# A change to a kernel

A Trainium2 kernel in raw Bass. Each change is traced through the code before it is run; then its result is given, and at the end why.

## The inputs

From the reference program:

~~~python
kernel_name = 'mk_adaln_attn_ffn_d1_seqx_r4_61bf44'
~~~

The reference program's inputs, by name, type and shape:

~~~text
x: float32 [32, 64, 256]
itok_B_0_7: int32 [32]
itok_B_0_8: int32 [32]
L0_cond_weight: float32 [8, 256, 256]
L0_cond_bias: float32 [8, 256]
L0_attn_Wq: float32 [256, 256]
L0_attn_bq: float32 [256]
L0_attn_Wk: float32 [256, 256]
L0_attn_bk: float32 [256]
L0_attn_Wv: float32 [256, 256]
L0_attn_bv: float32 [256]
L0_attn_Wo: float32 [256, 256]
L0_attn_bo: float32 [256]
L0_attn_alpha: float32 [16, 5]
L0_attn_phi: float32 [16, 5]
L0_attn_temperature: float32 [1]
L0_attn_gamma: float32 [256]
L0_attn_beta: float32 [256]
L0_cond2_W1: float32 [10, 256, 64]
L0_cond2_b1: float32 [10, 64]
L0_cond2_W2: float32 [10, 64, 256]
L0_cond2_b2: float32 [10, 256]
L0_cond2_gamma: float32 [10, 256]
L0_cond2_beta: float32 [10, 256]
L0_ffn_wf: float32 [256, 256]
L0_ffn_uf: float32 [256, 256]
L0_ffn_bf: float32 [256]
L0_ffn_wi: float32 [256, 256]
L0_ffn_ui: float32 [256, 256]
L0_ffn_bi: float32 [256]
L0_ffn_wc: float32 [256, 256]
L0_ffn_uc: float32 [256, 256]
L0_ffn_bc: float32 [256]
L0_ffn_wo: float32 [256, 256]
L0_ffn_uo: float32 [256, 256]
L0_ffn_bo: float32 [256]
L0_ffn_in_c: float32 [256]
~~~

## The kernel

This version passes the check below. Parts that the changes do not touch are left out, as marked.

~~~python
import math
from contextlib import ExitStack
import concourse.bass as bass
from concourse import mybir
P = 128
F32 = mybir.dt.float32
I32 = mybir.dt.int32
ALU = mybir.AluOpType
ACT = mybir.ActivationFunctionType
B, L, D = 32, 64, 256
KC = D // P
H, HD = 16, 16
SIZES = (4, 8, 8, 8, 4)
NG = len(SIZES)
FIRST = [sum(SIZES[:g]) for g in range(NG + 1)]
GROUP = [g for g in range(NG) for _ in range(SIZES[g])]
GB = max(SIZES)
NT = GB * L
HC = H // KC
NP = H // 2
PC = NP // KC
QB = GB // 2
PB = 4
NQ = B // PB
NR = PB * L
SLOTS = 3
HV = HD + 1
TB = 2
A = 64
NF = 5
FREQS = (31.0, 37.0, 41.0, 43.0, 47.0)
NSUB, NLANG = 8, 10
EPS_LN, EPS_W = 1e-5, 1e-10
GATES = 3
WC_COLS = KC * D + KC
WA_COLS = KC * A + 2 * KC
W2_COLS = D + 1
TURN_BITS = 20
TURN = float(1 << TURN_BITS)
PI_LOW = 3.1415925
ROUND = 1.5 * 2.0 ** 23
TWO_PI_HI = 6.28125
TWO_PI_LO = 2 * math.pi - TWO_PI_HI
C_BQ, C_BK = 0, 2
C_TEMP = 4
C_ALPHA = 5
C_PHI = C_ALPHA + NP * NF
C_COLS = C_PHI + NP * NF
GCOLS = GATES * P
ON_ACT = [2, 2, 3, 3, 3, 4, 3, 4, 3, 4, 3, 4, 3, 4, 3, 4, 3, 4, 3, 4, 3, 4, 3, 4, 3, 4, 3, 4, 3, 3, 3, 2]
ACT_BEFORE = [sum(ON_ACT[:n]) for n in range(B + 1)]
SCORE_AT = [NP * L * (GB - SIZES[0])] + [0] * (NG - 1)
UCOLS = NP * L
SCORES_FIRST = [True] + [False] * (NG - 1)
BIAS_BY_DVE = ()
BY_PE = (0, 1, 2, 6, 7)
BY_DVE = (3, 4, 5)
TAIL = (0, 3, 1, 4, 2, 5, 6, 7)
def pairs_of(n):
    per = NP // SIZES[GROUP[n]]
    k = n - FIRST[GROUP[n]]
    return range(k * per, (k + 1) * per)
def unit_at(n):
    g = GROUP[n]
    return SCORE_AT[g] + (n - FIRST[g]) * UCOLS
def score_tiles(g, c):
    return FIRST[g] + c * SIZES[g] // 2
def tiles_for(n):
    g = GROUP[n]
    c, k = divmod(pairs_of(n)[-1], PC)
    return score_tiles(g, c) + SIZES[g] // 2 - 1 + k // 2
def last_unit_in(lo, hi, g):
    return max((m + 1 for m in range(FIRST[g]) if unit_at(m) < hi and unit_at(m) + UCOLS > lo), default=0)
def wait(eng, sem, value):
    if value > 0:
        eng.wait_ge(sem, value)
def build(nc, x_in, xt_in, ids_in, small_in, cond_in, down_in, up_in, up_b_in, rows_in, bo_in, wq_in, wk_in, wv_in, bv_in, wo_in,
          gate_w_in, gate_u_in, gate_b_in, c0_in, c0t_in, wout_in, uout_in, eye_in, out):
    with ExitStack() as ctx:
        def sb(name, shape, dt=F32):
            return ctx.enter_context(nc.sbuf_tensor(name, shape, dt))
        def pb(name, shape, dt=F32):
            return ctx.enter_context(nc.psum_tensor(name, shape, dt))
        def sem(name):
            return ctx.enter_context(nc.semaphore(name))
# ... lines 86 to 98 left out
        gate_w = sb("gate_w", [P, KC, 2, GCOLS])
        gate_u = sb("gate_u", [P, KC, 2, GCOLS])
        gate_b = sb("gate_b", [P, GCOLS])
        wout = sb("wout", [P, KC, D])
        uout = sb("uout", [P, KC, D])
# ... lines 104 to 112 left out
        qT = sb("qT", [P, KC, NT])
        kT = sb("kT", [P, KC, NT])
        qm = sb("qm", [P, GB, 2, 2, L])
# ... lines 116 to 137 left out
        cst = sb("cst", [P, P])
        cT = sb("cT", [P, KC, L])
# ... lines 140 to 148 left out
        small_s, ids_s, eye_s, qk_s, attention_s, rest_s = sem("small_in"), sem("ids_in"), sem("eye_in"), sem("qk_in"), sem("attention_in"), sem("rest_in")
        setup_pool, setup_dve, setup_link = sem("setup_pool"), sem("setup_dve"), sem("setup_link")
        scaled, centred = sem("scaled"), sem("centred")
# ... lines 152 to 154 left out
        q_done, q_ready, qm_loaded = sem("q_done"), sem("q_ready"), sem("qm_loaded")
        k_done, k_ready, v_done, v_ready = sem("k_done"), sem("k_ready"), sem("v_done"), sem("v_ready")
        s_done, s_copied = sem("s_done"), sem("s_copied")
# ... lines 158 to 165 left out
        row_centred, bias_added, mask_part, mask_ready, qm_dve, qm_act = sem("row_centred"), sem("bias_added"), sem("mask_part"), sem("mask_ready"), sem("qm_dve"), sem("qm_act")
# ... lines 167 to 175 left out
        rest_consts = ((rows, rows_in), (wout, wout_in), (gate_w, gate_w_in), (gate_u, gate_u_in), (gate_b, gate_b_in), (cst, c0_in),
                       (cT, c0t_in), (uout, uout_in))
        block = ctx.enter_context(nc.Block())
        def scal(col):
            return small[:, col:col + 1]
        def halves(j):
            return ((u * L, 2 * j + u) for u in range(2))
        def unit(n):
            return sc[:, unit_at(n):unit_at(n) + UCOLS]
        def pair_in(n, p):
            w = SIZES[GROUP[n]] * L
            lo = (p - pairs_of(n)[0]) * w
            return slice(lo, lo + w)
        def part(q):
            return slice(2 * q, 2 * q + 2)
        def chunks(q):
            return pr[:, q % 2, :].rearrange("p (c n) -> p c n", c=KC)
        def tiles(q):
            return pr[:, q % 2, :].rearrange("p (u d) -> p u d", d=D)
        banks = {0: pf[:, 0, :], 1: pf[:, 1, :], 2: pav[:, :], 6: pr[:, 0, :], 7: pr[:, 1, :]}
        def flat(ap):
            return ap.rearrange("p u d -> p (u d)")
        @block.sync
        def _(sp):
            def load_x(g):
                wait(sp, y_ready, g)
                n = SIZES[g] * L
                sp.dma_start(xg[:, :, 0:n], x_in[:, :, FIRST[g] * L:FIRST[g] * L + n]).then_inc(x_loaded, 16)
            def load_cond(g, j):
                wait(sp, y_ready, g)
                for b in (2 * j, 2 * j + 1):
                    s = sp.value_load(ids[0:1, FIRST[g] + b:FIRST[g] + b + 1], min_val=0, max_val=NSUB - 1)
                    sp.dma_start(wc[:, b, :], cond_in[bass.ds(s, 1)].rearrange("a p n -> p (a n)")).then_inc(wc_loaded[j], 16)
            def load_rest(q):
                s2 = q % 2
                wait(sp, z_ready, q - 1)
                sp.dma_start(xt[:, s2], xt_in[part(q)].rearrange("u p d -> p u d")).then_inc(xt_loaded[s2], 16)
                for b in range(PB):
                    half = slice(b % 2 * L, b % 2 * L + L)
                    s = sp.value_load(ids[0:1, B + q * PB + b:B + q * PB + b + 1], min_val=0, max_val=NLANG - 1)
                    sp.dma_start(wa[:, s2, b, :], down_in[bass.ds(s, 1)].rearrange("a p n -> p (a n)")).then_inc(rest_loaded[s2], 16)
                    sp.dma_start(w2[half, s2, b // 2, :], up_in[bass.ds(s, 1)].rearrange("a p n -> p (a n)")).then_inc(rest_loaded[s2], 16)
                    sp.dma_start(b2[half, s2, b // 2, :], up_b_in[bass.ds(s, 1)].rearrange("a p n -> p (a n)")).then_inc(rest_loaded[s2], 16)
            def spread_q(g, c):
                sp.wait_ge(q_ready, g * KC + c + 1)
                wait(sp, s_done, score_tiles(g, c) // 2)
                for h in range(HC):
                    r = slice(HD * h, HD * h + HD)
                    sp.dma_start(qm[r, 0:SIZES[g], h % 2, h % 4 // 2, :],
                                 qT[r, c, 0:SIZES[g] * L].rearrange("p (b n) -> p b n", n=L)).then_inc(qm_loaded, 16)
            def load_attention_consts():
                for dst, src in attention_consts:
                    sp.dma_start(dst[:], src).then_inc(attention_s, 16)
            def load_rest_consts():
                for dst, src in rest_consts:
                    sp.dma_start(dst[:], src).then_inc(rest_s, 16)
            def store(k):
                q = TAIL[k]
                sp.wait_ge(tail_out, k + 1)
                sp.dma_start(out[part(q)].rearrange("u p d -> p u d"), go[:, part(q)]).then_inc(stored, 16)
# ... lines 236 to 239 left out
            sp.wait_ge(ids_s, 16)
            load_cond(0, 0)
            sp.dma_start(wq[:], wq_in).then_inc(qk_s, 16)
            sp.dma_start(wk[:], wk_in).then_inc(qk_s, 16)
            load_attention_consts()
            load_rest_consts()
            spread_q(0, 1)
            load_x(1)
            load_cond(1, 0)
            load_cond(1, 1)
            load_cond(1, 2)
            load_cond(1, 3)
            load_rest(0)
# ... lines 253 to 290 left out
        def _(pool):
            def rooted(dst, src, sem):
                pool.tensor_scalar(dst, src, EPS_LN, None, ALU.add).then_inc(pool_link, 1)
                links[0] += 1
                pool.wait_ge(pool_link, links[0])
                pool.tensor_tensor(dst, dst, mhalf[:, :], ALU.pow).then_inc(sem, 1)
            def deviation_out(q):
                pool.wait_ge(sq_ready, q + 1)
                rooted(rs[:, q % 2, :], var[:, q % 2, :], std_ready)
            def deviation_adapted(q):
                pool.wait_ge(stat_ready, q + 1)
                rooted(rs2[:, q % 2, :], mv[:, q % 2, :, 1:2].rearrange("p j o -> p (j o)"), dev_ready)
            links = [0]
            pool.memset(qm[:], 0.0).then_inc(setup_pool, 1)
            pool.memset(ones[:, :], 1.0).then_inc(setup_pool, 1)
            pool.memset(vz[:], 0.0).then_inc(setup_pool, 1)
            pool.wait_ge(setup_pool, 3)
            for u in range(2):
                pool.memset(vz[u * L:(u + 1) * L, :, :, u, HD:HV].rearrange("p b k o -> p (b k) o"), 1.0).then_inc(setup_pool, 1)
            pool.wait_ge(setup_pool, 5)
            pool.memset(mhalf[:, :], -0.5).then_inc(setup_pool, 1)
            pool.wait_ge(setup_pool, 6)
            deviation_out(0)
            deviation_adapted(0)
            deviation_out(1)
            deviation_adapted(1)
            deviation_out(2)
            deviation_adapted(2)
            deviation_out(3)
            deviation_adapted(3)
            deviation_out(4)
# ... lines 322 to 329 left out
        def _(pe):
            def project(dst, w, src, oc, n, sem):
                for kc in range(KC):
                    mm = pe.matmul(dst[:, 0:n], w[:, kc, oc * P:(oc + 1) * P], src[:, kc, 0:n],
                                   start=(kc == 0), stop=(kc == KC - 1))
                mm.then_inc(sem, 1)
            def turn(dst, src, nj, sem):
                for c in range(KC):
                    for j in range(nj):
                        mm = pe.transpose(dst[:, c, j * P:(j + 1) * P], src[:, j, c * P:(c + 1) * P], eye[:, :])
                mm.then_inc(sem, 1)
            def condition(q, h):
                g = GROUP[q * PB]
                j = 2 * q - FIRST[g] // 2 + h
                if j == 0:
                    pe.wait_ge(x_loaded, g * 16 + 16)
                    wait(pe, s_copied, FIRST[g])
                pe.wait_ge(wc_loaded[j], 32 * sum(SIZES[k] > 2 * j for k in range(g + 1)))
                for kc in range(KC):
                    for row, b in halves(j):
                        mm = pe.matmul(pft[row:row + L, j, :], xg[:, kc, b * L:(b + 1) * L], wc[:, b, kc * D:(kc + 1) * D],
                                       start=(kc == 0), stop=(kc == KC - 1))
                mm.then_inc(cond_done, 1)
            def turn_tokens(g):
                pe.wait_ge(tok_ready, FIRST[g + 1] // PB)
                turn(pf, ytok, SIZES[g] // 2, ty_done)
            def queries(g, c):
                pe.wait_ge(y_ready, g + 1)
                if g == 0:
                    pe.wait_ge(qk_s, 32)
                wait(pe, q_ready, g * KC + c)
                if c == 1 and SCORES_FIRST[g]:
                    pe.wait_ge(s_copied, FIRST[g] + SIZES[g] // 2)
                project(pf[:, 0, :], wq, yT, c, SIZES[g] * L, q_done)
            def keys(g, c):
                pe.wait_ge(y_ready, g + 1)
                wait(pe, k_ready, g * KC + c)
                project(pf[:, 1, :], wk, yT, c, SIZES[g] * L, k_done)
            def values(q, h):
                g = GROUP[q * PB]
                if q == 0 and h == 0:
                    pe.wait_ge(attention_s, 16 * len(attention_consts))
                    pe.wait_ge(setup_pool, 5)
                pe.wait_ge(s_copied, FIRST[g] + SIZES[g] // 2)
                pe.wait_ge(k_ready, g * KC + KC)
                pvw = pf[:].rearrange("p c (b n) -> p (c b) n", n=P)
                for b in range(q * PB - FIRST[g] + 2 * h, q * PB - FIRST[g] + 2 * h + 2):
                    for kc in range(KC):
                        for u in range(2):
                            mm = pe.matmul(pvw[u * L:(u + 1) * L, b, :], yT[:, kc, b * L:(b + 1) * L], wv[:, kc, u, :],
                                           start=(kc == 0), stop=(kc == KC - 1))
                mm.then_inc(v_done, 1)
            def scores(m):
                g = GROUP[2 * m]
                c, h = divmod(m - FIRST[g] // 2, SIZES[g] // 4)
                if 2 * m == FIRST[g]:
                    pe.wait_ge(k_ready, g * KC + (1 if SCORES_FIRST[g] else KC))
                if c == 1 and h == 0:
                    pe.wait_ge(v_ready, g + 1)
                if h == 0:
                    if m == 0:
                        pe.wait_ge(qm_dve, 1)
                        pe.wait_ge(qm_act, 1)
                    wait(pe, qm_loaded, (g * KC + c) * 16 * HC)
                wait(pe, s_copied, 2 * m)
                for k in range(PB):
                    b = h * PB + k
                    for u in range(2):
                        for r in range(2):
                            mm = pe.matmul(pf[u * L:(u + 1) * L, r, k * P:(k + 1) * P], kT[r * L:(r + 1) * L, c, b * L:(b + 1) * L],
                                           qm[r * L:(r + 1) * L, b, u, :, :], start=True, stop=True)
                mm.then_inc(s_done, 1)
            def weighted(n):
                g = GROUP[n]
                nb, fill = SIZES[g], 2 * NP // SIZES[g]
                pe.wait_ge(w_ready, n + 1)
                if n == FIRST[g]:
                    pe.wait_ge(v_ready, g + 1)
                if n % 2 == 0:
                    wait(pe, att_ready, n // 2)
                for p in pairs_of(n):
                    at = unit(n)[:, pair_in(n, p)]
                    for b in range(nb):
                        r = slice(b % 2 * L, b % 2 * L + L)
                        col = (b // 2 * fill + p % fill) * 2 * HV
                        mm = pe.matmul(pav[r, col:col + 2 * HV], at[:, b * L:(b + 1) * L], vz[:, b, p, :, :].rearrange("p u d -> p (u d)"),
                                       start=True, stop=True)
                mm.then_inc(pv_done, 1)
            def turned(q):
                g = GROUP[q * PB]
                pe.wait_ge(att_ready, FIRST[g + 1] // 2)
                wait(pe, go_kept, q - 1)
                j = 2 * q - FIRST[g] // 2
                turn(chunks(q), atq[:, j:j + 2], 2, at_done)
            def output_projection(q, j):
                pe.wait_ge(at_ready, q + 1)
                if q == 0:
                    pe.wait_ge(centred, 1)
                own = q in BIAS_BY_DVE
                if j == 0 and not own:
                    pe.matmul(pr[:, q % 2, :], ones[:, :], bo[:, :], start=True, stop=True)
                for kc in range(KC):
                    mm = pe.matmul(tiles(q)[:, j, :], stage[:, q % 2, kc, j * P:(j + 1) * P], wo[:, kc, :],
                                   start=(own and j == 0 and kc == 0), stop=(kc == KC - 1), skip_group_check=True)
                mm.then_inc(o_done, 1)
            def turn_residual(q):
                pe.wait_ge(x1_ready, q + 1)
                turn(chunks(q), x1[:, part(q)], 2, rt_done)
            def adapter_down(q):
                pe.wait_ge(rt_ready, q + 1)
                pe.wait_ge(rest_loaded[q % 2], (q // 2 + 1) * 48 * PB)
                for j in range(2):
                    for kc in range(KC):
                        for row, b in halves(j):
                            mm = pe.matmul(pr[row:row + L, q % 2, j * L:(j + 1) * L], wa[:, q % 2, b, kc * A:(kc + 1) * A],
                                           stage[:, q % 2, kc, b * L:(b + 1) * L], start=(kc == 0), stop=(kc == KC - 1))
                mm.then_inc(down_done, 1)
            def adapter_up(q):
                pe.wait_ge(h_ready, q + 1)
                for j in range(2):
                    for row, b in halves(j):
                        mm = pe.matmul(tiles(q)[row:row + L, j, :], hT[row:row + A, q % 2, j, :], w2[row:row + A, q % 2, j, 0:D],
                                       start=True, stop=True)
                mm.then_inc(up_done, 1)
            def turn_normed(q):
                pe.wait_ge(n_ready, q + 1)
                norm = stage[:, q % 2].rearrange("p c (u d) -> p (c u) d", d=D)
                turn(chunks(q), norm, 2, nt_done)
            def input_gates(n, kc):
                q, t = n // PB, n % PB
                if t == 0:
                    pe.wait_ge(z_ready, q + 1)
                if n == 0:
                    pe.wait_ge(scaled, 2)
                pe.wait_ge(bias_set, n + 1)
                for u in range(2):
                    pe.matmul(pg[n % 2][u * L:(u + 1) * L, 0:GCOLS], zT[:, q % 2, kc, t * L:(t + 1) * L], gate_w[:, kc, u, :],
                              start=False, stop=(kc == KC - 1), skip_group_check=True)
            def state_gates(n):
                wait(pe, ct_ready, n)
                for kc in range(KC):
                    for u in range(2):
                        mm = pe.matmul(pg[n % 2][u * L:(u + 1) * L, 0:GCOLS], cT[:, kc, :], gate_u[:, kc, u, :],
                                       start=False, stop=(kc == KC - 1), skip_group_check=True)
                mm.then_inc(gate_done, 1)
            def state_turned(n):
                pe.wait_ge(c_ready, n + 1)
                pe.transpose(pct[:, :], cst[:, :], eye[:, :]).then_inc(ct_done, 1)
            def output_part(q, j):
                pe.wait_ge(z_ready, q + 1)
                for kc in range(KC):
                    mm = pe.matmul(tiles(q)[:, j, :], zT[:, q % 2, kc, j * P:(j + 1) * P], wout[:, kc, :],
                                   start=(kc == 0 and j == 0), stop=(kc == KC - 1), skip_group_check=True)
                if j == 1:
                    mm.then_inc(go_done, 1)
            def output_kept(q, j):
                pe.wait_ge(go_kept, q + 1)
                pe.wait_ge(s_copied, B)
                if q == 2:
                    pe.wait_ge(att_ready, B // 2)
                pe.matmul(banks[q][:, j * D:(j + 1) * D], eye[:, :], go[:, 2 * q + j, :], start=(j == 0), stop=True, skip_group_check=True)
            def state_output():
                pe.wait_ge(ct_ready, B)
                for row in (0, L):
                    for kc in range(KC):
                        mm = pe.matmul(pg[0][row:row + L, 0:D], cT[:, kc, :], uout[:, kc, :], start=(kc == 0), stop=(kc == KC - 1))
                mm.then_inc(hoc_done, 1)
            def output_sum(q):
                pe.wait_ge(hoc_ready, 1)
                pe.matmul(banks[q], eye[:, :], hoc[:, :].rearrange("p (o d) -> p o d", o=1).to_broadcast([P, 2, D]),
                          start=False, stop=True, skip_group_check=True).then_inc(tail_pe, 1)
# ... lines 501 to 506 left out
            turn_tokens(0)
            queries(0, 0)
            keys(0, 0)
            scores(0)
            queries(0, 1)
            keys(0, 1)
            values(0, 0)
            values(0, 1)
            weighted(0)
            weighted(1)
            scores(1)
            weighted(2)
            weighted(3)
            condition(1, 0)
            condition(1, 1)
            condition(2, 0)
            condition(2, 1)
            turn_tokens(1)
# ... lines 525 to 822 left out
        def _(act):
            def tokens(q):
                g = GROUP[q * PB]
                h = 2 * q - FIRST[g] // 2
                act.wait_ge(cond_done, FIRST[g + 1] // 2)
                act.activation(ytok[:, h:h + 2, :], pft[:, h:h + 2, :], ACT.Copy).then_inc(tok_ready, 1)
            def queries(g, c):
                n = SIZES[g] * L
                if c == 0:
                    wait(act, qm_loaded, (g * KC - 1) * 16 * HC)
                act.wait_ge(q_done, g * KC + c + 1)
                act.activation(qT[:, c, 0:n], pf[:, 0, 0:n], ACT.Identity, scale=qs[:, 0:1], bias=bqs[:, c:c + 1]).then_inc(q_ready, 1)
            def keys(g, c):
                n = SIZES[g] * L
                act.wait_ge(k_done, g * KC + c + 1)
                if g > 0:
                    act.wait_ge(s_done, score_tiles(g - 1, c + 1) // 2)
                act.activation(kT[:, c, 0:n], pf[:, 1, 0:n], ACT.Identity, bias=scal(C_BK + c)).then_inc(k_ready, 1)
            def mask_queries():
                act.wait_ge(q_ready, 1)
                act.wait_ge(setup_pool, 1)
                act.wait_ge(mask_ready, 1)
                nb = SIZES[0]
                for u in range(2):
                    op = act.activation(qm[:, 0:nb, u, 1, :], qT[:, 0, 0:nb * L].rearrange("p (b n) -> p b n", n=L),
                                        ACT.Identity, scale=mask[:, 1, u:u + 1])
                op.then_inc(qm_act, 1)
            def copy_scores(n):
                g, r = GROUP[n], n % 2
                nb = SIZES[g]
                c, h = divmod(n // 2 - FIRST[g] // 2, nb // 4)
                lo = SCORE_AT[g] + (c * PC + 2 * r) * nb * L
                wait(act, pv_done, last_unit_in(lo, lo + 2 * nb * L, g))
                act.wait_ge(s_done, n // 2 + 1)
                act.activation(sc[:, lo:lo + 2 * nb * L].rearrange("p (k b n) -> p b k n", k=2, n=L)[:, h * PB:(h + 1) * PB],
                               pf[:, r, :].rearrange("p (b k n) -> p b k n", b=PB, k=2), ACT.Copy).then_inc(s_copied, 1)
            def angle(n, f):
                if f == NF - ON_ACT[n]:
                    act.wait_ge(s_copied, tiles_for(n))
                    wait(act, score_ready, n - (SLOTS - 1))
                for p in pairs_of(n):
                    r = pair_in(n, p)
                    op = act.activation(ang[:, n % SLOTS, f, r], unit(n)[:, r], ACT.Identity,
                                        scale=TURN / FREQS[f], bias=phase[:, p * NF + f:p * NF + f + 1])
                op.then_inc(angle_act, 1)
            def sines(n, load):
                if load:
                    act.preload_act_table_set("silu_and_others")
                act.wait_ge(angle_ready, n + 1)
                a = ang[:, n % SLOTS, :, :].rearrange("p f n -> p (f n)")
                act.activation(a.bitcast(F32), a, ACT.Sin, scale=2 * PI_LOW / TURN, bias=qs[:, 3:4]).then_inc(sine_ready, 1)
            def weights(n, load):
                if load:
                    act.preload_act_table_set("sigmoid_and_others")
                act.wait_ge(score_ready, n + 1)
                act.activation(unit(n), unit(n), ACT.Sigmoid).then_inc(w_ready, 1)
            def turned(q):
                act.wait_ge(at_done, q + 1)
                act.activation(stage[:, q % 2], chunks(q), ACT.Copy).then_inc(at_ready, 1)
            def squares(q):
                act.wait_ge(o_done, 2 * q + 2)
                if q in BIAS_BY_DVE:
                    act.wait_ge(bias_added, BIAS_BY_DVE.index(q) + 1)
                for j in range(2):
                    op = act.activation(x1[:, 2 * q + j, :], tiles(q)[:, j, :], ACT.Square, scale=1.0 / math.sqrt(D),
                                        accum_out=var[:, q % 2, j:j + 1])
                op.then_inc(sq_ready, 1)
            def residual_turned(q):
                act.wait_ge(rt_done, q + 1)
                act.activation(stage[:, q % 2], chunks(q), ACT.Copy).then_inc(rt_ready, 1)
            def keep_output_part(q):
                act.wait_ge(go_done, q + 1)
                act.activation(flat(go[:, part(q)]), pr[:, q % 2, :], ACT.Copy).then_inc(go_kept, 1)
            def gate_bias(n):
                act.activation(pg[n % 2][:, 0:GCOLS], gate_b[:, :], ACT.Copy).then_inc(bias_set, 1)
            def gates(n):
                act.wait_ge(gate_done, n + 1)
                act.activation(gat[:, :], pg[n % 2][:, 0:GCOLS], ACT.Tanh).then_inc(gate_ready, 1)
                if n + 2 < B:
                    act.wait_ge(gate_ready, n + 1)
                    gate_bias(n + 2)
            def tail_tanhed(k):
                q = TAIL[k]
                if q in BY_PE:
                    act.wait_ge(tail_pe, BY_PE.index(q) + 1)
                    src = banks[q]
                else:
                    act.wait_ge(tail_sum, BY_DVE.index(q) + 1)
                    src = flat(go[:, part(q)])
                act.activation(flat(go[:, part(q)]), src, ACT.Tanh).then_inc(tail_tanh, 1)
            def halved():
                act.wait_ge(rest_s, 16 * len(rest_consts))
                sig = slice(0, 2 * P)
                act.activation(gate_w[:, :, :, sig], gate_w[:, :, :, sig], ACT.Copy, scale=0.5)
                act.activation(gate_b[:, sig], gate_b[:, sig], ACT.Copy, scale=0.5).then_inc(scaled, 1)
                act.activation(gate_u[:, :, :, sig], gate_u[:, :, :, sig], ACT.Copy, scale=0.25)
                act.activation(gate_u[:, :, :, 2 * P:GCOLS], gate_u[:, :, :, 2 * P:GCOLS], ACT.Copy, scale=0.5)
                act.activation(uout[:], uout[:], ACT.Copy, scale=0.5)
                act.activation(cst[:, :], cst[:, :], ACT.Copy, scale=2.0)
                act.activation(cT[:], cT[:], ACT.Copy, scale=2.0).then_inc(scaled, 1)
                act.wait_ge(scaled, 2)
                for n in range(2):
                    gate_bias(n)
            act.wait_ge(ids_s, 16)
            for j in range(1, SIZES[0] // 2):
                for b in (2 * j, 2 * j + 1):
                    s = act.value_load(ids[0:1, b:b + 1], min_val=0, max_val=NSUB - 1)
                    act.dma_start(wc[:, b, :], cond_in[bass.ds(s, 1)].rearrange("a p n -> p (a n)")).then_inc(wc_loaded[j], 16)
            act.preload_act_table_set("silu_and_others")
            act.wait_ge(small_s, 16)
            act.wait_ge(setup_dve, 1)
            tokens(0)
            queries(0, 0)
            keys(0, 0)
            mask_queries()
            copy_scores(0)
            copy_scores(1)
            queries(0, 1)
            keys(0, 1)
            angle(0, 3)
            angle(0, 4)
            sines(0, True)
            weights(0, True)
            angle(1, 3)
            angle(1, 4)
            sines(1, True)
            weights(1, True)
            copy_scores(2)
            copy_scores(3)
            angle(2, 2)
            angle(2, 3)
            angle(2, 4)
            sines(2, True)
            weights(2, True)
            angle(3, 2)
# ... lines 958 to 964 left out
            keys(1, 0)
            queries(1, 1)
            keys(1, 1)
            turned(0)
            squares(0)
            residual_turned(0)
            halved()
            keep_output_part(0)
            gates(0)
            gates(1)
            gates(2)
            gates(3)
            copy_scores(4)
# ... lines 978 to 1235 left out
        def _(dve):
            done = [0]
            def setup(ins):
                done[0] += 1
                ins.then_inc(setup_link, 1)
                dve.wait_ge(setup_link, done[0])
# ... lines 1242 to 1262 left out
            dve.wait_ge(setup_dve, 1)
            def centre_output_weights():
                dve.wait_ge(attention_s, 16 * len(attention_consts))
                dve.tensor_reduce(wom[:, :], wo[:], mybir.AxisListType.X, ALU.add).then_inc(setup_link, 1)
                setup(dve.tensor_reduce(bom[:, :], bo[:, 0:D], mybir.AxisListType.X, ALU.add))
                done[0] += 1
                dve.wait_ge(setup_link, done[0])
                dve.tensor_scalar(wom[:, :], wom[:, :], -1.0 / D, None, ALU.mult).then_inc(setup_link, 1)
                setup(dve.tensor_scalar(bom[:, :], bom[:, :], -1.0 / D, None, ALU.mult))
                done[0] += 1
                dve.wait_ge(setup_link, done[0])
                for kc in range(KC):
                    dve.tensor_scalar(wo[:, kc, :], wo[:, kc, :], wom[:, kc:kc + 1], None, ALU.add)
                dve.tensor_scalar(bo[:, :], bo[:, :], bom[:, :], None, ALU.add).then_inc(centred, 1)
            def mask_queries():
                dve.wait_ge(q_ready, 1)
                dve.wait_ge(setup_pool, 1)
                dve.wait_ge(mask_ready, 1)
                nb = SIZES[0]
                for u in range(2):
                    op = dve.tensor_scalar(qm[:, 0:nb, u, 0, :], qT[:, 0, 0:nb * L].rearrange("p (b n) -> p b n", n=L),
                                           mask[:, 0, u:u + 1], None, ALU.mult)
                op.then_inc(qm_dve, 1)
            def conditioned(g):
                n, nb = SIZES[g] * L, SIZES[g]
                dve.wait_ge(ty_done, g + 1)
                bias = wc[:, 0:nb, KC * D:KC * D + KC].rearrange("p b (c o) -> p c b o", o=1).to_broadcast([P, KC, nb, L])
                dve.tensor_tensor(yT[:, :, 0:n].rearrange("p c (b n) -> p c b n", n=L),
                                  pf[:, :, 0:n].rearrange("p c (b n) -> p c b n", n=L), bias, ALU.add).then_inc(y_ready, 1)
            def values(g):
                nb = SIZES[g]
                if g == 0:
                    dve.wait_ge(setup_pool, 5)
                dve.wait_ge(v_done, FIRST[g + 1] // 2)
                wait(dve, pv_done, FIRST[g])
                vw = pf[:].rearrange("p c (b k d) -> p (c b) k d", k=NP, d=HD)
                for u in range(2):
                    r = slice(u * L, (u + 1) * L)
                    bias = bv[r, :].rearrange("p (o k d) -> p o k d", o=1, d=HD).to_broadcast([L, nb, NP, HD])
                    op = dve.tensor_tensor(vz[r, 0:nb, :, u, 0:HD], vw[r, 0:nb], bias, ALU.add)
                op.then_inc(v_ready, 1)
            def angle(n, f):
                if f == 0:
                    dve.wait_ge(s_copied, tiles_for(n))
                    wait(dve, score_ready, n - (SLOTS - 1))
                for p in pairs_of(n):
                    r = pair_in(n, p)
                    op = dve.tensor_scalar(ang[:, n % SLOTS, f, r], unit(n)[:, r], TURN / FREQS[f],
                                           phase[:, p * NF + f:p * NF + f + 1], ALU.mult, ALU.add)
                op.then_inc(angle_raw, 1)
            def wrap(n):
                dve.wait_ge(angle_raw, NF * (n + 1) - ACT_BEFORE[n + 1])
                dve.wait_ge(angle_act, ACT_BEFORE[n + 1])
                a = ang[:, n % SLOTS, :, :].rearrange("p f n -> p (f n)")
                dve.tensor_scalar(a, a, (1 << TURN_BITS) - 1, None, ALU.bitwise_and).then_inc(angle_ready, 1)
            def add_sine(n, f):
                if f == 0:
                    dve.wait_ge(sine_ready, n + 1)
                else:
                    dve.wait_ge(score_part, n * (NF - 1) + f)
                for p in pairs_of(n):
                    r = pair_in(n, p)
                    amp = scal(C_ALPHA + p * NF + f)
                    sine = ang[:, n % SLOTS, f, r].bitcast(F32)
                    if f == 0:
                        op = dve.tensor_scalar(unit(n)[:, r], sine, amp, None, ALU.mult)
                    else:
                        op = dve.scalar_tensor_tensor(out=unit(n)[:, r], in0=sine, scalar=amp, in1=unit(n)[:, r], op0=ALU.mult, op1=ALU.add)
                op.then_inc(score_ready if f == NF - 1 else score_part, 1)
            def divided(m):
                g = GROUP[2 * m]
                k, qb, hs = m - FIRST[g] // 2, SIZES[g] // 2, 32 // SIZES[g]
                units = pav[:, 0:16 * HV].rearrange("p (q h d) -> p q h d", q=qb, d=HV)
                dens = pav[:, 0:16 * HV].rearrange("p (h d) -> p h d", d=HV)[:, :, HD:HV]
                dve.wait_ge(pv_done, 2 * m + 2)
                wait(dve, att_ready, m)
                if k == 0:
                    wait(dve, at_done, FIRST[g] // PB)
                dve.tensor_scalar(rden[:, :], dens.rearrange("p h o -> p (h o)"), EPS_W, None, ALU.add).then_inc(att_part, 1)
                dve.wait_ge(att_part, 2 * m + 1)
                dve.reciprocal(rden[:, :], rden[:, :]).then_inc(att_part, 1)
                dve.wait_ge(att_part, 2 * m + 2)
                dve.tensor_tensor(atq[:, 0:qb, hs * HD * k:hs * HD * (k + 1)].rearrange("p q (h d) -> p q h d", d=HD), units[:, :, :, 0:HD],
                                  rden[:, :].rearrange("p (q h o) -> p q h o", q=qb, o=1).to_broadcast([P, qb, hs, HD]),
                                  ALU.mult).then_inc(att_ready, 1)
            links = [0]
            def link(ins):
                links[0] += 1
                ins.then_inc(rest_link, 1)
                dve.wait_ge(rest_link, links[0])
            def centre_output_row():
                dve.wait_ge(rest_s, 16 * len(rest_consts))
                link(dve.tensor_reduce(rowm[:, :], rows[:, 3, :], mybir.AxisListType.X, ALU.add))
                link(dve.tensor_scalar(rowm[:, :], rowm[:, :], -1.0 / D, None, ALU.mult))
                dve.tensor_scalar(rows[:, 3, :], rows[:, 3, :], rowm[:, :], None, ALU.add).then_inc(row_centred, 1)
            def row(k):
                return rows[:, k:k + 1, :].to_broadcast([P, 2, D])
            def shifted(q):
                if q == 0:
                    dve.wait_ge(rest_s, 16 * len(rest_consts))
                dve.wait_ge(xt_loaded[q % 2], (q // 2 + 1) * 16)
                dve.tensor_tensor(xt[:, q % 2], xt[:, q % 2], row(1), ALU.add).then_inc(xt_ready, 1)
            def output_bias(q):
                dve.wait_ge(o_done, 2 * q + 2)
                dve.wait_ge(row_centred, 1)
                dve.tensor_tensor(tiles(q), tiles(q), row(3), ALU.add).then_inc(bias_added, 1)
            def residual(q):
                dve.wait_ge(std_ready, q + 1)
                for j in range(2):
                    op = dve.scalar_tensor_tensor(out=x1[:, 2 * q + j, :], in0=tiles(q)[:, j, :], scalar=rs[:, q % 2, j:j + 1], in1=rows[:, 0, :],
                                                  op0=ALU.mult, op1=ALU.mult)
                op.then_inc(x1_part, 1)
            def residual_added(q):
                dve.wait_ge(x1_part, q + 1)
                dve.wait_ge(xt_ready, q + 1)
                dve.tensor_tensor(x1[:, part(q)], x1[:, part(q)], xt[:, q % 2], ALU.add).then_inc(x1_ready, 1)
            def hidden(q):
                dve.wait_ge(down_done, q + 1)
                link(dve.tensor_tensor(hT[:, q % 2], pr[:, q % 2, 0:2 * L].rearrange("p (j n) -> p j n", n=L),
                                       w2[:, q % 2, :, D:D + 1].to_broadcast([P, 2, L]), ALU.add))
                dve.tensor_scalar(hT[:, q % 2], hT[:, q % 2], 0.0, None, ALU.max).then_inc(h_ready, 1)
            def base(q):
                dve.wait_ge(rest_loaded[q % 2], (q // 2 + 1) * 48 * PB)
                dve.wait_ge(x1_ready, q + 1)
                dve.tensor_tensor(b2[:, q % 2], x1[:, part(q)], b2[:, q % 2], ALU.add).then_inc(base_ready, 1)
            def adapted(q):
                dve.wait_ge(base_ready, q + 1)
                dve.wait_ge(up_done, q + 1)
                dve.tensor_tensor(b2[:, q % 2], tiles(q), b2[:, q % 2], ALU.add).then_inc(x2_ready, 1)
            def moments(q):
                dve.wait_ge(x2_ready, q + 1)
                for j in range(2):
                    op = dve.bn_stats(stat[:, q % 2, j, :], b2[:, q % 2, j, :])
                link(op)
                for j in range(2):
                    op = dve.bn_aggr(mv[:, q % 2, j, :], stat[:, q % 2, j, :])
                op.then_inc(stat_ready, 1)
            def normalise(q):
                dve.wait_ge(dev_ready, q + 1)
                norm = stage[:, q % 2].rearrange("p c (u d) -> p (c u) d", d=D)
                for j in range(2):
                    op = dve.tensor_scalar(norm[:, j, :], b2[:, q % 2, j, :], mv[:, q % 2, j, 0:1], rs2[:, q % 2, j:j + 1],
                                           ALU.subtract, ALU.mult)
                op.then_inc(n_ready, 1)
            def of_language(q, k):
                col = KC * A + KC * k
                return wa[:, q % 2, :, col:col + KC].rearrange("p b (c o) -> p c b o", o=1).to_broadcast([P, KC, PB, L])
            def modulated(q):
                dve.wait_ge(nt_done, q + 1)
                wait(dve, gate_done, PB * (q - 1))
                wait(dve, z_ready, q - 1)
                wait(dve, go_done, q - 1)
                z = zT[:, q % 2].rearrange("p c (b n) -> p c b n", n=L)
                dve.tensor_tensor(z, chunks(q).rearrange("p c (b n) -> p c b n", n=L), of_language(q, 0), ALU.mult).then_inc(z_part, 1)
            def shifted_language(q):
                dve.wait_ge(z_part, q + 1)
                z = zT[:, q % 2].rearrange("p c (b n) -> p c b n", n=L)
                dve.tensor_tensor(z, z, of_language(q, 1), ALU.add).then_inc(z_ready, 1)
            def cell_step(n):
                dve.wait_ge(gate_ready, n + 1)
                dve.scalar_tensor_tensor(out=fc[:, 0, :], in0=gat[:, 0:P], scalar=1.0, in1=cst[:, :],
                                         op0=ALU.add, op1=ALU.mult).then_inc(cell, 1)
                dve.scalar_tensor_tensor(out=fc[:, 1, :], in0=gat[:, P:2 * P], scalar=1.0, in1=gat[:, 2 * P:3 * P],
                                         op0=ALU.add, op1=ALU.mult).then_inc(cell, 1)
                dve.wait_ge(cell, 2 * n + 2)
                dve.scalar_tensor_tensor(out=cst[:, :], in0=fc[:, 0, :], scalar=0.5, in1=fc[:, 1, :],
                                         op0=ALU.mult, op1=ALU.add).then_inc(c_ready, 1)
            def state_copy(n):
                dve.wait_ge(ct_done, n + 1)
                dve.tensor_copy(cT[:].rearrange("p c n -> p (c n)"), pct[:, :]).then_inc(ct_ready, 1)
            def state_output():
                dve.wait_ge(hoc_done, 1)
                dve.tensor_tensor(hoc[:, :], pg[0][:, 0:D], rows[:, 2, :], ALU.add).then_inc(hoc_ready, 1)
            def tail_added(q):
                dve.wait_ge(go_kept, q + 1)
                dve.wait_ge(hoc_ready, 1)
                dve.tensor_tensor(go[:, part(q)], go[:, part(q)], hoc[:, :].rearrange("p (o d) -> p o d", o=1).to_broadcast([P, 2, D]),
                                  ALU.add).then_inc(tail_sum, 1)
            def tail_residual(k):
                q = TAIL[k]
                dve.wait_ge(tail_tanh, k + 1)
                dve.tensor_tensor(go[:, part(q)], go[:, part(q)], x1[:, part(q)], ALU.add).then_inc(tail_out, 1)
            conditioned(0)
            mask_queries()
            values(0)
            centre_output_weights()
            angle(0, 0)
            angle(0, 1)
            angle(0, 2)
            wrap(0)
            add_sine(0, 0)
            add_sine(0, 1)
# ... lines 1455 to 1461 left out
            add_sine(1, 0)
            add_sine(1, 1)
            add_sine(1, 2)
            add_sine(1, 3)
            add_sine(1, 4)
            divided(0)
            angle(2, 0)
            angle(2, 1)
            wrap(2)
            add_sine(2, 0)
            add_sine(2, 1)
            add_sine(2, 2)
            add_sine(2, 3)
# ... lines 1475 to 1875 left out
_OUT = (B * L // P, P, D)
def kernel(**inputs):
# ... lines 1878 to 1881 left out
    def chunked(w):
        o, i = w.shape
        return w.T.reshape(i // P, P, o).transpose(1, 0, 2)
    def cols(v):
        return v.reshape(KC, P).T
# ... lines 1887 to 1891 left out
    def by_pair(v):
        v = v.reshape(NP, 2, NF).transpose(1, 0, 2).reshape(2, 1, NP * NF)
        return np.broadcast_to(v, (2, L, NP * NF)).reshape(P, NP * NF)
# ... lines 1895 to 1903 left out
    def gate_cols(ws):
        w = np.stack([chunked(w).reshape(P, KC, 2, P) for w in ws], axis=3)
        return w.reshape(P, KC, 2, GATES * P)
    gate_b = np.stack([a["L0_ffn_" + n].reshape(2, P) for n in ("bf", "bi", "bc")], axis=1).reshape(2, 1, GATES * P)
    arrays = {
        "x": x, "xt": xt, "ids": ids, "small": small, "cond": cond, "down": down, "up": up,
        "up_b": np.broadcast_to(a["L0_cond2_b2"][:, None, :], (NLANG, L, D)), "rows_of": rows_of,
        "bo": np.tile(a["L0_attn_bo"].reshape(1, D), (1, 2)),
# ... lines 1912 to 1922 left out
    for name, v in arrays.items():
        v = np.ascontiguousarray(v)
        feeds[f"in_{name}"] = v
        args.append(nc.dram_tensor(f"in_{name}", v.shape, mybir.dt.from_np(v.dtype), kind="ExternalInput").ap())
    args.append(nc.dram_tensor("out_t", _OUT, F32, kind="ExternalOutput").ap())
# ... lines 1928 to 1932 left out
~~~

## The check

Each version is built for the chip and then run in the instruction-level simulator with its race detector on. The run must end, and the outputs must be finite and agree with the reference within bounds. A version can fail by a data race, a semaphore race, a deadlock, NaN or inf, wrong values, a read of memory that it has not written, or a refusal by the build. The simulator fills memory that was never written with NaN and refuses most reads of bytes that still belong to an earlier tile.

## Change 1, to the kernel above

~~~diff
--- before.py
+++ after.py
@@ -243,7 +243,6 @@
             sp.dma_start(wk[:], wk_in).then_inc(qk_s, 16)
             load_attention_consts()
             load_rest_consts()
-            spread_q(0, 1)
             load_x(1)
             load_cond(1, 0)
             load_cond(1, 1)
@@ -300,6 +299,16 @@
             def deviation_adapted(q):
                 pool.wait_ge(stat_ready, q + 1)
                 rooted(rs2[:, q % 2, :], mv[:, q % 2, :, 1:2].rearrange("p j o -> p (j o)"), dev_ready)
+            def halved():
+                pool.wait_ge(rest_s, 16 * len(rest_consts))
+                sig = slice(0, 2 * P)
+                pool.tensor_scalar(gate_b[:, sig], gate_b[:, sig], 0.5, None, ALU.mult).then_inc(scaled, 1)
+                pool.tensor_scalar(gate_w[:, :, :, sig], gate_w[:, :, :, sig], 0.5, None, ALU.mult)
+                pool.tensor_scalar(gate_u[:, :, :, sig], gate_u[:, :, :, sig], 0.25, None, ALU.mult)
+                pool.tensor_scalar(gate_u[:, :, :, 2 * P:GCOLS], gate_u[:, :, :, 2 * P:GCOLS], 0.5, None, ALU.mult)
+                pool.tensor_scalar(uout[:], uout[:], 0.5, None, ALU.mult)
+                pool.tensor_scalar(cst[:, :], cst[:, :], 2.0, None, ALU.mult)
+                pool.tensor_scalar(cT[:], cT[:], 2.0, None, ALU.mult).then_inc(scaled, 1)
             links = [0]
             pool.memset(qm[:], 0.0).then_inc(setup_pool, 1)
             pool.memset(ones[:, :], 1.0).then_inc(setup_pool, 1)
@@ -312,6 +321,7 @@
             pool.wait_ge(setup_pool, 6)
             deviation_out(0)
             deviation_adapted(0)
+            halved()
             deviation_out(1)
             deviation_adapted(1)
             deviation_out(2)
@@ -344,6 +354,7 @@
                 if j == 0:
                     pe.wait_ge(x_loaded, g * 16 + 16)
                     wait(pe, s_copied, FIRST[g])
+                    wait(pe, v_ready, g)
                 pe.wait_ge(wc_loaded[j], 32 * sum(SIZES[k] > 2 * j for k in range(g + 1)))
                 for kc in range(KC):
                     for row, b in halves(j):
@@ -370,7 +381,7 @@
                 if q == 0 and h == 0:
                     pe.wait_ge(attention_s, 16 * len(attention_consts))
                     pe.wait_ge(setup_pool, 5)
-                pe.wait_ge(s_copied, FIRST[g] + SIZES[g] // 2)
+                pe.wait_ge(s_copied, FIRST[g] + SIZES[g] // (1 if SCORES_FIRST[g] else 2))
                 pe.wait_ge(k_ready, g * KC + KC)
                 pvw = pf[:].rearrange("p c (b n) -> p (c b) n", n=P)
                 for b in range(q * PB - FIRST[g] + 2 * h, q * PB - FIRST[g] + 2 * h + 2):
@@ -385,19 +396,21 @@
                 if 2 * m == FIRST[g]:
                     pe.wait_ge(k_ready, g * KC + (1 if SCORES_FIRST[g] else KC))
                 if c == 1 and h == 0:
-                    pe.wait_ge(v_ready, g + 1)
-                if h == 0:
-                    if m == 0:
-                        pe.wait_ge(qm_dve, 1)
-                        pe.wait_ge(qm_act, 1)
-                    wait(pe, qm_loaded, (g * KC + c) * 16 * HC)
+                    pe.wait_ge(k_ready, g * KC + KC)
+                    if not SCORES_FIRST[g]:
+                        pe.wait_ge(v_ready, g + 1)
+                if h == 0 and g == 0:
+                    pe.wait_ge(qm_dve, c + 1)
+                    pe.wait_ge(qm_act, c + 1)
+                if h == 0 and g > 0:
+                    pe.wait_ge(qm_loaded, ((g - 1) * KC + c + 1) * 16 * HC)
                 wait(pe, s_copied, 2 * m)
                 for k in range(PB):
                     b = h * PB + k
                     for u in range(2):
                         for r in range(2):
                             mm = pe.matmul(pf[u * L:(u + 1) * L, r, k * P:(k + 1) * P], kT[r * L:(r + 1) * L, c, b * L:(b + 1) * L],
-                                           qm[r * L:(r + 1) * L, b, u, :, :], start=True, stop=True)
+                                           qm[r * L:(r + 1) * L, b + (c * PB if g == 0 else 0), u, :, :], start=True, stop=True)
                 mm.then_inc(s_done, 1)
             def weighted(n):
                 g = GROUP[n]
@@ -510,11 +523,11 @@
             scores(0)
             queries(0, 1)
             keys(0, 1)
+            scores(1)
             values(0, 0)
             values(0, 1)
             weighted(0)
             weighted(1)
-            scores(1)
             weighted(2)
             weighted(3)
             condition(1, 0)
@@ -829,7 +842,9 @@
             def queries(g, c):
                 n = SIZES[g] * L
                 if c == 0:
-                    wait(act, qm_loaded, (g * KC - 1) * 16 * HC)
+                    wait(act, qm_loaded, (g - 1) * KC * 16 * HC)
+                    if g == 1:
+                        act.wait_ge(qm_dve, KC)
                 act.wait_ge(q_done, g * KC + c + 1)
                 act.activation(qT[:, c, 0:n], pf[:, 0, 0:n], ACT.Identity, scale=qs[:, 0:1], bias=bqs[:, c:c + 1]).then_inc(q_ready, 1)
             def keys(g, c):
@@ -838,13 +853,13 @@
                 if g > 0:
                     act.wait_ge(s_done, score_tiles(g - 1, c + 1) // 2)
                 act.activation(kT[:, c, 0:n], pf[:, 1, 0:n], ACT.Identity, bias=scal(C_BK + c)).then_inc(k_ready, 1)
-            def mask_queries():
-                act.wait_ge(q_ready, 1)
+            def mask_queries(c):
+                act.wait_ge(q_ready, c + 1)
                 act.wait_ge(setup_pool, 1)
                 act.wait_ge(mask_ready, 1)
                 nb = SIZES[0]
                 for u in range(2):
-                    op = act.activation(qm[:, 0:nb, u, 1, :], qT[:, 0, 0:nb * L].rearrange("p (b n) -> p b n", n=L),
+                    op = act.activation(qm[:, c * PB:c * PB + nb, u, 1, :], qT[:, c, 0:nb * L].rearrange("p (b n) -> p b n", n=L),
                                         ACT.Identity, scale=mask[:, 1, u:u + 1])
                 op.then_inc(qm_act, 1)
             def copy_scores(n):
@@ -910,17 +925,8 @@
                     act.wait_ge(tail_sum, BY_DVE.index(q) + 1)
                     src = flat(go[:, part(q)])
                 act.activation(flat(go[:, part(q)]), src, ACT.Tanh).then_inc(tail_tanh, 1)
-            def halved():
-                act.wait_ge(rest_s, 16 * len(rest_consts))
-                sig = slice(0, 2 * P)
-                act.activation(gate_w[:, :, :, sig], gate_w[:, :, :, sig], ACT.Copy, scale=0.5)
-                act.activation(gate_b[:, sig], gate_b[:, sig], ACT.Copy, scale=0.5).then_inc(scaled, 1)
-                act.activation(gate_u[:, :, :, sig], gate_u[:, :, :, sig], ACT.Copy, scale=0.25)
-                act.activation(gate_u[:, :, :, 2 * P:GCOLS], gate_u[:, :, :, 2 * P:GCOLS], ACT.Copy, scale=0.5)
-                act.activation(uout[:], uout[:], ACT.Copy, scale=0.5)
-                act.activation(cst[:, :], cst[:, :], ACT.Copy, scale=2.0)
-                act.activation(cT[:], cT[:], ACT.Copy, scale=2.0).then_inc(scaled, 1)
-                act.wait_ge(scaled, 2)
+            def first_biases():
+                act.wait_ge(scaled, 1)
                 for n in range(2):
                     gate_bias(n)
             act.wait_ge(ids_s, 16)
@@ -934,11 +940,14 @@
             tokens(0)
             queries(0, 0)
             keys(0, 0)
-            mask_queries()
+            mask_queries(0)
             copy_scores(0)
             copy_scores(1)
             queries(0, 1)
             keys(0, 1)
+            mask_queries(1)
+            copy_scores(2)
+            copy_scores(3)
             angle(0, 3)
             angle(0, 4)
             sines(0, True)
@@ -947,8 +956,6 @@
             angle(1, 4)
             sines(1, True)
             weights(1, True)
-            copy_scores(2)
-            copy_scores(3)
             angle(2, 2)
             angle(2, 3)
             angle(2, 4)
@@ -968,7 +975,7 @@
             turned(0)
             squares(0)
             residual_turned(0)
-            halved()
+            first_biases()
             keep_output_part(0)
             gates(0)
             gates(1)
@@ -1274,13 +1281,13 @@
                 for kc in range(KC):
                     dve.tensor_scalar(wo[:, kc, :], wo[:, kc, :], wom[:, kc:kc + 1], None, ALU.add)
                 dve.tensor_scalar(bo[:, :], bo[:, :], bom[:, :], None, ALU.add).then_inc(centred, 1)
-            def mask_queries():
-                dve.wait_ge(q_ready, 1)
+            def mask_queries(c):
+                dve.wait_ge(q_ready, c + 1)
                 dve.wait_ge(setup_pool, 1)
                 dve.wait_ge(mask_ready, 1)
                 nb = SIZES[0]
                 for u in range(2):
-                    op = dve.tensor_scalar(qm[:, 0:nb, u, 0, :], qT[:, 0, 0:nb * L].rearrange("p (b n) -> p b n", n=L),
+                    op = dve.tensor_scalar(qm[:, c * PB:c * PB + nb, u, 0, :], qT[:, c, 0:nb * L].rearrange("p (b n) -> p b n", n=L),
                                            mask[:, 0, u:u + 1], None, ALU.mult)
                 op.then_inc(qm_dve, 1)
             def conditioned(g):
@@ -1443,9 +1450,10 @@
                 dve.wait_ge(tail_tanh, k + 1)
                 dve.tensor_tensor(go[:, part(q)], go[:, part(q)], x1[:, part(q)], ALU.add).then_inc(tail_out, 1)
             conditioned(0)
-            mask_queries()
+            mask_queries(0)
+            centre_output_weights()
+            mask_queries(1)
             values(0)
-            centre_output_weights()
             angle(0, 0)
             angle(0, 1)
             angle(0, 2)
~~~

### Trace

1. The hunks, in order.
- SP: `spread_q(0, 1)` goes, and with it 8 × 16 = 128 increments of `qm_loaded`.
- Pool: new `halved()` on `gate_b`, `gate_w`, `gate_u`, `uout`, `cst` and `cT`, with `scaled` +1 twice, called after `deviation_adapted(0)`.
- PE `condition`: adds `wait(pe, v_ready, g)`.
- PE `values`: `s_copied` target becomes 4 for group 0.
- PE `scores`: new waits on `k_ready`, `qm_dve`, `qm_act` and `qm_loaded`, and `qm` slot `b + c*PB` in group 0.
- PE order: `scores(1)` moves before `values(0, 0)`.
- ACT `queries`: new `qm_loaded` target, plus `qm_dve` at g = 1.
- ACT and DVE `mask_queries(c)`: write `qm` slots `c*PB` to `c*PB+3`.
- ACT: `halved` becomes `first_biases`; `copy_scores(2)` and `(3)` move earlier.
- DVE order: masks 0, centring, masks 1, values.

2. Are the `qm` indices in bounds and meaningful? GB = 8. For c = 1, nb = 4, so the masks write slots 4..7, and scores(1) has c,h = divmod(1, 1) = (1, 0) and reads b + 4 = 4..7. `kT` still uses b = 0..3 in chunk 1. Shapes on both sides are [128, 4, 64]. The destination matches the reads.

3. Does a full-partition mask write spoil the zeros later groups need? In `spread_q`, head h has rows 16h..16h+15 and goes to slot indices `h % 2` and `h % 4 // 2`, the same for either chunk. The masks have those two indices and no chunk index. Mask construction is left out, but chunk 0 already uses it in slots 0..3 before group 1 spreads there. A chunk-independent mask leaves the same zeros in 4..7. Both engines first wait for `setup_pool` >= 1, the `qm` memset, and they write different fourth indices (0 on DVE, 1 on ACT).

4. Group 0 by hand. scores(0) waits `k_ready` 1, `qm_dve` 1 and `qm_act` 1, then writes banks 0 and 1 of `pf`. ACT copies 0 and 1 bring `s_copied` to 2. queries(0, 1) waits for `q_ready` 1 and `s_copied` 2, and writes bank 0; keys(0, 1) follows in bank 1. ACT writes `qT` and then `kT` chunk 1, giving `q_ready` 2 and `k_ready` 2. scores(1) waits `k_ready` 2, `qm_dve` 2, `qm_act` 2 and `s_copied` 2. `k_ready` 2 comes after the ACT read of bank 0 on a strict FIFO queue, so neither bank has an open reader. That closes the reuse of `pf` by scores(1).

5. Does dropping `v_ready` before scores(1) open anything? `values(0, ·)` now comes after it and waits `s_copied` 4. Copies 2 and 3 wait for `s_done` 2 and read both banks. The values write four blocks of 128 columns, all bank 0. DVE `values(0)` waits `v_done` 2, then reads them. The next writer that names `pf` is turn_tokens(1); before it on PE, weighted(0) waits `v_ready` 1 and condition(1, 0) waits `v_ready` 1. Whether `pft` shares `pf` is left out, but the wait covers that case too.

6. Can this order lock up? ACT goes masks 0, copies 0 and 1, queries and keys chunk 1, masks 1, copies 2 and 3. Copy 2 needs scores(1), which needs DVE masks 1. DVE first runs `centre_output_weights`, which needs `attention_s`; SP issues those DMAs before `load_x(1)`, its first wait on `y_ready` 1. DVE `values(0)` comes after masks 1, so no cycle arises. With values kept ahead of masks 1 there would have been one: values need `s_copied` 4, hence scores(1). The reorder avoids it. For g >= 2, condition's `v_ready` g adds no cycle: it already waited for `s_copied` FIRST[g], and the second-chunk scores of group g-1 waited for `v_ready` g.

7. `qm_loaded` counts. Spread (1, 0) is now first. scores in group 1 wait (0+0+1)·128 = 128 and then 256; group 4 waits (6+1)·128 = 896 and 1024, which is eight spreads. ACT queries(2, 0) waits 256, both group 1 spreads, and queries(4, 0) waits 768. Could two spreads in flight fill one target? Spread (1, 1) waits for `s_done` score_tiles(1, 1)//2 = 4, after scores(2) and (3) had met 128. Spread (2, 0) waits for `s_done` 6, after 256. Targets stay separated.

8. Reuse at the group boundary. Spread (1, 0) waits `s_done` 2; scores(1) had waited for both mask writes, so writes and reads of slots 0..7 are finished. Spread (0, 1) used to protect the DVE/DMA reads of `qT`. Now queries(1, 0) on ACT waits `qm_dve` 2. `kT` chunk 0 waits `s_done` 1 and chunk 1 waits `s_done` 2. Those hold.

9. Moved copies: copy_scores(2) has c = 1, r = 0, lo = 2048 + 4·256 = 3072; copy 3 has lo = 3584. Units 0 and 1 occupy 2048..3071. Angles and sigmoids of tiles 0 and 1 do not meet the copies. `last_unit_in` is 0 for group 0. `tiles_for` values 1, 2, 3, 4 are reached no later.

10. Pool `halved`. Operands are fp32 SBUF, with at most three free dimensions, e.g. `gate_w[:, :, :, sig]` [128, 2, 2, 256]; immediates match the `tensor_scalar` form in `rooted`. No PSUM is touched. `rest_s` at 16·8 = 128 covers every source DMA. Factors are unchanged: 0.5 for `gate_w` and `gate_b`, 0.25 and 0.5 for `gate_u`, 0.5 for `uout`, 2 for the state.

11. Does the last increment cover the earlier, unsignalled Pool writes? The Trainium skill's GPSIMD page warns that cores are not barriered between instructions, but each core finishes its own share before the next, and completion needs all eight with writes landed. Completion of the `cT` instruction therefore implies the earlier shares landed. No Pool instruction here reads another core's output; each tensor region is scaled once. The same argument makes `scaled` 1 mean `gate_b`.

12. Readers: `first_biases` waits `scaled` 1 and reads only `gate_b`. PE `input_gates(0)` waits `scaled` 2 before `gate_w`; `state_gates` and `state_output` follow on its queue. DVE `cell_step(0)` reads `cst` after `gate_ready`, downstream of that wait. The ACT wait for `rest_s` went with the old block, yet the Pool wait carries it to the unscaled third of `gate_b`.

13. Could ACT block Pool? `scaled` 1 needs `stat_ready` 1, reached through `up_done`, `down_done` and `rt_ready` 1; residual_turned(0) precedes `first_biases`. The next ACT item, keep_output_part(0), already needed that chain through `z_ready`. PE and DVE call order there is partly left out, but no printed dependency runs back to `bias_set`.

14. Weighing: no printed line leaves a fault. The riskiest new access is scores(1) writing `pf` before values and reading `qm` slots 4..7; `k_ready` 2, `qm_dve` 2 and `qm_act` 2 close it, and `s_copied` 4 closes the following values write. The forecast is a pass, with remaining doubt in the omitted call order and PSUM layout.

Verdict before the run: it passes the check (chance of passing: 86 in 100).

### Result

The version passed the check.

## Why change 1 passed

A near version deadlocked:

~~~text
DeadlockException: Deadlock detected!
simulate(): machine quiescent with 67 timeline(s) still parked — deadlock:
  core 0 I-1404: parked on SemWait { wait: SyncWait { sync_type: semaphore, id: 144, ant_name: Some("sq_ready"), wait_mode: sem_ge_imm, wait_value: Some(1), wait_reg: None }, receive_overhead_ns: 35 }
  core 0 I-1538: parked on SemWait { wait: SyncWait { sync_type: semaphore, id: 128, ant_name: Some("v_ready"), wait_mode: sem_ge_imm, wait_value: Some(1), wait_reg: None }, receive_overhead_ns: 29 }
[cut]
~~~

From that version to this one:

~~~diff
--- before.py
+++ after.py
@@ -524,9 +524,9 @@
             queries(0, 1)
             keys(0, 1)
-            weighted(0)
-            weighted(1)
             scores(1)
             values(0, 0)
             values(0, 1)
+            weighted(0)
+            weighted(1)
             weighted(2)
             weighted(3)
@@ -946,4 +946,7 @@
             queries(0, 1)
             keys(0, 1)
+            mask_queries(1)
+            copy_scores(2)
+            copy_scores(3)
             angle(0, 3)
             angle(0, 4)
@@ -954,7 +957,4 @@
             sines(1, True)
             weights(1, True)
-            mask_queries(1)
-            copy_scores(2)
-            copy_scores(3)
             angle(2, 2)
             angle(2, 3)
@@ -1453,4 +1453,6 @@
             mask_queries(0)
             centre_output_weights()
+            mask_queries(1)
+            values(0)
             angle(0, 0)
             angle(0, 1)
@@ -1472,6 +1474,4 @@
             add_sine(1, 4)
             divided(0)
-            mask_queries(1)
-            values(0)
             angle(2, 0)
             angle(2, 1)
~~~

The place most open to a break is the group 0 start-up order. `weighted(0)` does `pe.wait_ge(v_ready, g + 1)`. The only source of that increment is DVE `values(0)`, which waits `dve.wait_ge(v_done, FIRST[g + 1] // 2)`, that is 2. Both `v_done` increments come from PE `values(0, 0)` and `values(0, 1)`. This version issues those before `weighted(0)`, and puts DVE `mask_queries(1)` and `values(0)` before the first angles and `divided(0)`. It also puts ACT `mask_queries(1)`, `copy_scores(2)` and `copy_scores(3)` before ACT's first angles and `sines(0, True)`, which would otherwise wait for DVE work that now follows `values(0)`. `scores(1)` therefore gets `qm_dve` 2, values get `s_copied` 4, and `v_ready` 1 arrives.

The near version placed `weighted(0)` and `weighted(1)` ahead of `scores(1)` and both `values` on PE. PE then waits for an increment that depends on its own later instructions. The message's `v_ready` wait for 1, I-1538, is likely that wait. DVE closed a second loop: `divided(0)` waits `pv_done` 2 from the weighted matmuls, while `values(0)` stood after it. The `sq_ready` wait, I-1404, is likely Pool's `deviation_out(0)`, stalled downstream.

The rule comes from the code: a wait must not depend on an increment issued later on its own in-order instruction stream. The message confirms the stall.

The trace in hindsight. Step 6 decided it: it followed `scores(1)` to DVE `mask_queries(1)`, and values to `s_copied` 4. Step 5 named `weighted(0)` waiting `v_ready` 1 after values. Neither traced the `pv_done` 2 wait of `divided(0)`, the near version's second loop.

Recounted: `qm_loaded` targets 128, 256, 896 and 1024, `s_done` gates 2, 4 and 6, copy offsets 3072 and 3584, `tiles_for` 1 to 4, and `rest_s` 128.

Steps 3, 5 and 13 leaned on left-out lines: mask construction, the `pft` layout, and the PE and DVE call order. The pass settles those doubts for the simulator only. Step 11 rests on the skill's GPSIMD page, and nothing here was run on a chip.

To carry over. When calls are moved within per-engine instruction streams, follow each wait back to its increment and check that no step of that chain is issued after the wait on the same engine, including loops through a second engine such as `divided(0)` and `values(0)`.
